# A change to a kernel

A Trainium2 kernel in Tile for eight cores. Each change is traced through the code before it is run; then its result is given, and at the end why.

## The inputs

From the reference program:

~~~python
kernel_name = 'mk_seq_postln_d1_jaxref_r8_d5901f'
_drawn_inputs = setup_float32
def setup_float32(seed: int=0):
    np.random.seed(seed)
    _w = jnp.asarray
    def _L0_attn_setup():
        import jax, jax.numpy as jnp
        import numpy as np
        import math
        B, T, C = (2, 256, 256)
        NH, L = (16, 128)
        key = jax.random.key(0)
        ks = jax.random.split(key, 7)
        s = 0.02
        return {'x': jax.random.normal(ks[0], (B, T, C), dtype=jnp.float32), 'W_lat': jax.random.normal(ks[1], (C, L), dtype=jnp.float32) * s, 'b_lat': jnp.zeros((L,), dtype=jnp.float32), 'W_d': jax.random.normal(ks[2], (C, NH * L), dtype=jnp.float32) * s, 'b_d': jnp.zeros((NH * L,), dtype=jnp.float32), 'W_proj': jax.random.normal(ks[3], (NH * L, C), dtype=jnp.float32) * s, 'b_proj': jnp.zeros((C,), dtype=jnp.float32)}
    _L0_attn_in = _L0_attn_setup()
    def _L0_ffn_setup():
        import jax, jax.numpy as jnp
        import numpy as np
        B, S, D, DFF = (4, 512, 256, 1024)
        CAPACITY_FACTOR = 0.5
        K = int(CAPACITY_FACTOR * S)
        key = jax.random.key(0)
        ks = jax.random.split(key, 5)
        hidden_states = jax.random.normal(ks[0], (B, S, D), dtype=jnp.float32)
        router_weight = jax.random.normal(ks[1], (D,), dtype=jnp.float32) * 0.02
        router_bias = jnp.zeros((1,), dtype=jnp.float32)
        w1 = jax.random.normal(ks[2], (D, DFF), dtype=jnp.float32) * (1.0 / np.sqrt(D))
        b1 = jnp.zeros((DFF,), dtype=jnp.float32)
        w2 = jax.random.normal(ks[3], (DFF, D), dtype=jnp.float32) * (1.0 / np.sqrt(DFF))
        b2 = jnp.zeros((D,), dtype=jnp.float32)
        return {'hidden_states': hidden_states, 'router_weight': router_weight, 'router_bias': router_bias, 'w1': w1, 'b1': b1, 'w2': w2, 'b2': b2}
    _L0_ffn_in = _L0_ffn_setup()
    _d = {'L0_attn_x': _L0_attn_in['x'], 'L0_attn_W_lat': _L0_attn_in['W_lat'], 'L0_attn_b_lat': _L0_attn_in['b_lat'], 'L0_attn_W_d': _L0_attn_in['W_d'], 'L0_attn_b_d': _L0_attn_in['b_d'], 'L0_attn_W_proj': _L0_attn_in['W_proj'], 'L0_attn_b_proj': _L0_attn_in['b_proj'], 'L0_ffn_router_weight': _L0_ffn_in['router_weight'], 'L0_ffn_router_bias': _L0_ffn_in['router_bias'], 'L0_ffn_w1': _L0_ffn_in['w1'], 'L0_ffn_b1': _L0_ffn_in['b1'], 'L0_ffn_w2': _L0_ffn_in['w2'], 'L0_ffn_b2': _L0_ffn_in['b2']}
    _x0 = _d['L0_attn_x']
    _d['L0_attn_x'] = jax.random.normal(jax.random.fold_in(jax.random.key(0), 1), (2, 512, 256), dtype=_x0.dtype)
    del _x0
    return _d
def setup_float32(seed=0):
    import zlib
    import numpy as np
    out = dict(_drawn_inputs(seed))
    spreads = {'L0_attn_b_lat': (0.0, 0.1),
     'L0_attn_b_d': (0.0, 2.0),
     'L0_attn_b_proj': (0.0, 0.1),
     'L0_ffn_b1': (0.0, 0.596),
     'L0_ffn_b2': (0.0, 0.411)}
    factors = {'L0_attn_W_d': 6.639}
    for name, (base, spread) in spreads.items():
        noise = np.random.default_rng([zlib.crc32(name.encode()), seed]).standard_normal(out[name].shape)
        drawn = base * np.exp(spread * noise) if base else spread * noise
        out[name] = jnp.asarray(drawn.astype(out[name].dtype))
    for name, factor in factors.items():
        out[name] = (out[name] * factor).astype(out[name].dtype)
    return out
def setup_inputs():
    return {k: jnp.asarray(v).astype(jnp.bfloat16) for k, v in setup_float32(0).items()}
~~~

## The kernel

This version passes the check below.

~~~python
import math
import ml_dtypes
import numpy as np
import concourse.bass as bass
from concourse import mybir
BF = mybir.dt.bfloat16
F32 = mybir.dt.float32
I32 = mybir.dt.int32
ALU = mybir.AluOpType
ACT = mybir.ActivationFunctionType
SCALE = 1.0 / math.sqrt(128.0)
TINY = float(np.finfo(np.float32).tiny)
EPS = 1e-5
ALL_OK = 0x45800000
SAFE = 1e15
def input_shard_spec():
    return {"L0_attn_x": ("core_a", None, None)}
def kernel(tc, ins, outs):
    nc = tc.nc
    x, w_lat, b_lat = ins["L0_attn_x"], ins["L0_attn_W_lat"], ins["L0_attn_b_lat"]
    w_d, b_d = ins["L0_attn_W_d"], ins["L0_attn_b_d"]
    w_proj, b_proj = ins["L0_attn_W_proj"], ins["L0_attn_b_proj"]
    rw, rb = ins["L0_ffn_router_weight"], ins["L0_ffn_router_bias"]
    w1, b1, w2, b2 = ins["L0_ffn_w1"], ins["L0_ffn_b1"], ins["L0_ffn_w2"], ins["L0_ffn_b2"]
    out = outs[0]
    groups = [list(range(8))]
    NT = 224 + 32 + 6
    tab = np.zeros((8, 128, NT), np.float32)
    s = np.arange(128)[:, None]
    j = np.arange(32)[None, :]
    for pid in range(8):
        c = pid % 4
        tab[pid, :, 96:128] = s == 4 * j + c
        tab[pid, :, 224:256] = (s - 4 * j) <= c
        tab[pid, :, 256] = c
        tab[pid, :, 257:261] = pid // 4
    tab_d = nc.inline_tensor(tab.astype(ml_dtypes.bfloat16).reshape(8 * 128, NT), name="tab")
    eye_d = nc.inline_tensor(np.eye(128, dtype=np.float32).astype(ml_dtypes.bfloat16), name="eye")
    pid_a = nc.scalar.partition_id()
    with (
        tc.manual_schedule(),
        tc.sbuf_pool(name="const", bufs=1) as cp,
        tc.sbuf_pool(name="work", bufs=1) as wp,
        tc.sbuf_pool(name="ring", bufs=2) as rp,
        tc.psum_pool(name="ps", bufs=1) as pp,
    ):
        def bank(name, shape, dt=F32):
            return pp.tile([128] + shape, dt, name=name)
        x_sb = cp.tile([128, 4, 256], BF, name="x_sb")
        nc.sync.dma_start(out=x_sb[:], in_=x[0].rearrange("(k s) d -> s k d", s=128))
        ident = cp.tile([128, 128], BF, name="ident")
        nc.sync.dma_start(out=ident[:], in_=eye_d[:, :])
        wl = cp.tile([128, 2, 128], BF, name="wl")
        nc.sync.dma_start(out=wl[:], in_=w_lat.rearrange("(k p) l -> p k l", p=128))
        tb = cp.tile([128, NT], BF, name="tb")
        nc.scalar.dma_start(out=tb[:], in_=tab_d[bass.ds(pid_a * 128, 128), :])
        brow = cp.tile([32, 128], BF, name="brow")
        nc.gpsimd.dma_start(out=brow[0:16, :], in_=b_d.rearrange("(h l) -> h l", l=128))
        nc.gpsimd.dma_start(out=brow[16:17, :], in_=b_lat.rearrange("(o l) -> o l", o=1))
        wd = cp.tile([128, 2, 2048], BF, name="wd")
        wd_src = w_d.rearrange("(k p) n -> p k n", p=128)
        nc.sync.dma_start(out=wd[:, :, 0:512], in_=wd_src[:, :, 0:512])
        nc.sync.dma_start(out=wd[:, :, 512:1024], in_=wd_src[:, :, 512:1024])
        nc.sync.dma_start(out=wd[:, :, 1024:2048], in_=wd_src[:, :, 1024:2048])
        wpj = cp.tile([128, 16, 256], BF, name="wpj")
        wp_src = w_proj.rearrange("(h p) n -> p h n", p=128)
        nc.sync.dma_start(out=wpj[:, 0:8, :], in_=wp_src[:, 0:8, :])
        nc.sync.dma_start(out=wpj[:, 8:16, :], in_=wp_src[:, 8:16, :])
        w1s = cp.tile([128, 2, 1024], BF, name="w1s")
        nc.sync.dma_start(out=w1s[:], in_=w1.rearrange("(k p) n -> p k n", p=128))
        w2s = cp.tile([128, 8, 256], BF, name="w2s")
        nc.sync.dma_start(out=w2s[:], in_=w2.rearrange("(k p) n -> p k n", p=128))
        def sel(k):
            return tb[:, 96 - 32 * k : 224 - 32 * k]
        mask = tb[:, 224:256]
        dum = cp.tile([128, 512], BF, name="dum")
        nc.vector.memset(dum[:], 0.0)
        d1 = cp.tile([128, 1], F32, name="d1")
        nc.vector.memset(d1[:], 0.0)
        nc.scalar.activation(d1[:], d1[:], ACT.Exp)
        def spin(n, w=512):
            pw = bank("yt", [512])
            for _ in range(n):
                nc.tensor.matmul(pw[:, 0:w], lhsT=dum[:, 0:128], rhs=dum[:, 0:w], start=True, stop=True)
        spin(24, 128)
        ones = cp.tile([128, 128], BF, name="ones")
        nc.vector.memset(ones[:], 1.0)
        kaug = cp.tile([128, 4, 129], BF, name="kaug")
        nc.vector.memset(kaug[:, :, 128:129], 1.0)
        PT = []
        for i in range(2):
            t = cp.tile([128, 4 * 544], BF, name=f"PT{i}")
            (nc.vector if i == 0 else nc.gpsimd).memset(t[:], 0.0)
            PT.append(t)
        rowb = cp.tile([128, 1536], BF, name="rowb")
        nc.gpsimd.memset(rowb[:], 0.0)
        nc.gpsimd.dma_start(out=rowb[0:1, 0:256], in_=b_proj.rearrange("(o l) -> o l", o=1))
        nc.gpsimd.dma_start(out=rowb[0:1, 256:512], in_=b2.rearrange("(o l) -> o l", o=1))
        nc.gpsimd.dma_start(out=rowb[0:1, 512:1536], in_=b1.rearrange("(o l) -> o l", o=1))
        rwb = cp.tile([128, 256], BF, name="rwb")
        nc.gpsimd.dma_start(out=rwb[:], in_=rw.rearrange("(o d) -> o d", o=1).broadcast_to([128, 256]))
        rwm = cp.tile([128, 1], F32, name="rwm")
        rwc = cp.tile([128, 256], F32, name="rwc")
        rbb = cp.tile([128, 1], BF, name="rbb")
        nc.gpsimd.dma_start(out=rbb[:], in_=rb.rearrange("(o d) -> o d", o=1).broadcast_to([128, 1]))
        eye = cp.tile([128, 128], F32, name="eye")
        nc.gpsimd.tensor_copy(eye[:], ident[:])
        tok = wp.tile([128, 4, 128], I32, name="tok")
        nc.gpsimd.iota(tok[:], [[1, 4], [-4, 128]], base=0, channel_multiplier=4)
        tokf = wp.tile([128, 4, 128], F32, name="tokf")
        nc.gpsimd.tensor_copy(tokf[:], tok[:])
        cf = wp.tile([128, 1], F32, name="cf")
        nc.gpsimd.tensor_copy(cf[:], tb[:, 256:257])
        bm = wp.tile([128, 4, 1], I32, name="bm")
        nc.gpsimd.tensor_copy(bm[:], tb[:, 257:261].unsqueeze(2))
        eps_t = wp.tile([128, 4, 128], F32, name="eps_t")
        nc.gpsimd.tensor_scalar(eps_t[:], tokf[:], cf[:, 0:1], TINY, ALU.is_lt, ALU.mult)
        qtok = wp.tile([128, 512], I32, name="qtok")
        nc.gpsimd.iota(qtok[:], [[1, 512]], base=0, channel_multiplier=-4)
        epsc = cp.tile([128, 2], F32, name="epsc")
        nc.gpsimd.memset(epsc[:, 0:1], EPS)
        nc.gpsimd.memset(epsc[:, 1:2], 0.25 * EPS)
        xT = cp.tile([128, 2, 4, 128], BF, name="xT")
        xqT = cp.tile([128, 2, 128], BF, name="xqT")
        for k in range(2):
            px = bank("sA" if k == 0 else "sB", [4, 128], BF)
            for b in range(4):
                nc.tensor.transpose(px[:, b, :], x_sb[:, b, 128 * k : 128 * (k + 1)], ident[:])
            if k == 0:
                nc.scalar.copy(xT[:, k, :, :], px[:])
                pxq = bank("yA", [2, 128])
                for kk in range(2):
                    for b in range(4):
                        nc.tensor.matmul(
                            pxq[:, kk, 32 * b : 32 * b + 32],
                            lhsT=x_sb[:, b, 128 * kk : 128 * (kk + 1)],
                            rhs=tb[:, 96:128],
                            start=True,
                            stop=True,
                        )
                nc.vector.tensor_copy(xqT[:], pxq[:])
            else:
                nc.vector.tensor_copy(xT[:, k, :, :], px[:])
        pb = bank("yB", [32], BF)
        nc.tensor.transpose(pb[:, 0:17], brow[0:17, :], ident[0:17, 0:17])
        bcol = cp.tile([128, 17], F32, name="bcol")
        nc.vector.tensor_copy(bcol[:], pb[:, 0:17])
        qT = cp.tile([128, 16, 128], BF, name="qT")
        def emit_q(g):
            pq = bank("q", [4, 128])
            for hh in range(4):
                h = 4 * g + hh
                for k in range(2):
                    nc.tensor.matmul(
                        pq[:, hh, :], lhsT=wd[:, k, 128 * h : 128 * (h + 1)], rhs=xqT[:, k, :], start=k == 0, stop=k == 1
                    )
            nc.vector.tensor_tensor(
                qT[:, 4 * g : 4 * g + 4, :],
                pq[:],
                bcol[:, 4 * g : 4 * g + 4].unsqueeze(2).broadcast_to([128, 4, 128]),
                ALU.add,
            )
        emit_q(0)
        kT = cp.tile([128, 4, 128], BF, name="kT")
        pk = bank("sC", [4, 128])
        for k in range(2):
            nc.tensor.matmul(pk[:], lhsT=wl[:, k, :], rhs=xT[:, k, :, :], start=k == 0, stop=k == 1)
        for b in range(0, 4, 2):
            nc.scalar.activation(kT[:, b : b + 2, :], pk[:, b : b + 2, :], ACT.Identity, bias=bcol[:, 16:17])
        def emit_s(g):
            q4 = qT[:, 4 * g : 4 * g + 4, :]
            pt = PT[g % 2]
            sA = bank("sA", [4, 128])
            sB = bank("sB", [4, 96])
            sC = bank("sC", [384])
            sC2 = sC[:, 0:256].rearrange("p (h m) -> p h m", h=4)
            sC3 = sC[:, 256:384].rearrange("p (h m) -> p h m", h=4)
            dst = [sA[:], sB[:], sC2, sC3]
            for k in range(4):
                nc.tensor.matmul(dst[k], lhsT=kT[:, k, :], rhs=q4[:, :, 32 * k : 128], start=True, stop=True)
            for k in range(4):
                o = pt[:, 512 * k : 512 * k + 512].rearrange("p (h m) -> p h m", h=4)[:, :, 32 * k : 128]
                nc.scalar.activation(o, dst[k], ACT.Exp, scale=SCALE)
        def emit_mask(g):
            pt = PT[g % 2]
            dg = (
                pt[:].rearrange("p (k w) -> p k w", w=544)[:, :, 0:512].rearrange("p k (h m) -> p k h m", m=128)[:, :, :, 0:32]
            )
            nc.vector.tensor_tensor(dg, dg, mask.unsqueeze(1).unsqueeze(1).broadcast_to([128, 4, 4, 32]), ALU.mult)
        rd = cp.tile([128, 16, 1], F32, name="rd")
        YN = {}
        YT = {}
        def emit_av(g):
            pt = PT[g % 2]
            for half in range(2):
                h0 = 4 * g + 2 * half
                py = bank("yA" if half == 0 else "yB", [2, 129])
                for hh in range(2):
                    for k in range(4):
                        o = 512 * k + 128 * (2 * half + hh)
                        nc.tensor.matmul(py[:, hh, :], lhsT=pt[:, o : o + 128], rhs=kaug[:, k, :], start=k == 0, stop=k == 3)
                nc.vector.reciprocal(rd[:, h0 : h0 + 2, :], py[:, :, 128:129])
                yn = rp.tile([128, 2, 128], BF, name=f"yn{half}")
                nc.vector.tensor_tensor(yn[:], py[:, :, 0:128], rd[:, h0 : h0 + 2, :].broadcast_to([128, 2, 128]), ALU.mult)
                YN[g, half] = yn
        def emit_tr(g):
            yt = rp.tile([128, 4, 128], BF, name="yt")
            YT[g] = yt
            if g == 3:
                for half in range(2):
                    pyt = bank("yt" if half == 0 else "yB", [2, 128], BF)
                    yn = YN.pop((g, half))
                    for hh in range(2):
                        nc.tensor.transpose(pyt[:, hh, :], yn[:, hh, :], ident[:])
                    (nc.scalar.copy if half == 0 else nc.vector.tensor_copy)(yt[:, 2 * half : 2 * half + 2, :], pyt[:])
                return
            pyt = bank("yt", [4, 128], BF)
            for half in range(2):
                yn = YN.pop((g, half))
                for hh in range(2):
                    nc.tensor.transpose(pyt[:, 2 * half + hh, :], yn[:, hh, :], ident[:])
            nc.scalar.copy(yt[:], pyt[:])
        emit_s(0)
        pka = bank("yB", [4, 128], BF)
        for b in range(4):
            nc.tensor.transpose(pka[:, b, :], kT[:, b, :], ident[:])
        nc.vector.tensor_copy(kaug[:, :, 0:128], pka[:])
        emit_q(1)
        po = bank("acc", [256])
        for b in range(4):
            nc.tensor.matmul(po[:], lhsT=sel(b), rhs=x_sb[:, b, :], start=b == 0, stop=False)
        def emit_proj(g):
            yt = YT.pop(g)
            for hh in range(4):
                nc.tensor.matmul(po[:], lhsT=yt[:, hh, :], rhs=wpj[:, 4 * g + hh, :], start=False, stop=g == 3 and hh == 3)
        emit_mask(0)
        for g in range(4):
            if g == 3:
                nc.vector.scalar_tensor_tensor(rwc[:], rwb[:], 1.0 / 256.0, rwb[:], ALU.mult, ALU.bypass, accum_out=rwm[:])
                nc.vector.tensor_scalar(rwc[:], rwb[:], rwm[:, 0:1], None, ALU.subtract)
            if g < 3:
                emit_s(g + 1)
            if g < 2:
                emit_q(g + 2)
            if g > 0:
                emit_tr(g - 1)
            if g < 3:
                emit_mask(g + 1)
            emit_av(g)
            if g > 0:
                emit_proj(g - 1)
        nc.scalar.activation(d1[:], epsc[:, 0:1], ACT.Sqrt)
        emit_tr(3)
        oke = wp.tile([128, 2, 16], BF, name="oke")
        rd2 = rd[:].rearrange("p h o -> p (h o)")
        nc.gpsimd.tensor_scalar(oke[:, 0, :], rd2, 1.0 / SAFE, None, ALU.is_gt)
        nc.gpsimd.tensor_scalar(oke[:, 1, :], rd2, SAFE, None, ALU.is_lt)
        pok = bank("sC", [32])
        nc.tensor.matmul(pok[:], lhsT=ones[:], rhs=oke[:].rearrange("p i h -> p (i h)"), start=True, stop=True)
        okj = wp.tile([128, 32], F32, name="okj")
        okn = wp.tile([128, 1], F32, name="okn")
        nc.scalar.activation(okj[:], pok[:], ACT.Identity, accum_out=okn[:])
        nc.tensor.matmul(po[:], lhsT=ones[:], rhs=rowb[:, 0:256], start=False, stop=False)
        emit_proj(3)
        fs = bank("sA", [512])
        ft = bank("sB", [4, 128], BF)
        fy = bank("sC", [128])
        n_ok = nc.values_load(
            okn[0:1, 0:1].bitcast(I32),
            min_val=0,
            max_val=ALL_OK,
            skip_runtime_bounds_check_because="the bits of a count of 128 x 32 flags",
        )
        with tc.If(n_ok < ALL_OK):
            fm = wp.tile([128, 4, 128], F32, name="fm")
            nc.vector.memset(fm[:], 0.0)
            fe = wp.tile([128, 512], F32, name="fe")
            fp = wp.tile([128, 512], BF, name="fp")
            fpt = wp.tile([128, 4, 128], BF, name="fpt")
            fyt = wp.tile([128, 128], BF, name="fyt")
            fx = wp.tile([128, 4], F32, name="fx")
            nc.vector.tensor_scalar(fe[:], qtok[:], cf[:, 0:1], -1e38, ALU.is_gt, ALU.mult)
            for b in range(4):
                nc.tensor.matmul(po[:], lhsT=sel(b), rhs=x_sb[:, b, :], start=b == 0, stop=False)
            nc.tensor.matmul(po[:], lhsT=ones[:], rhs=rowb[:, 0:256], start=False, stop=True)
            fmf = fm[:].rearrange("p k s -> p (k s)")
            with tc.For_i(0, 16, hint_engines=()) as h:
                q1 = qT[:, bass.ds(h, 1), :].rearrange("p o m -> p (o m)")
                w1h = wpj[:, bass.ds(h, 1), :].rearrange("p o n -> p (o n)")
                nc.tensor.matmul(fs[:], lhsT=q1, rhs=kT[:].rearrange("p k s -> p (k s)"), start=True, stop=True)
                nc.vector.tensor_tensor(fmf, fs[:], fe[:], ALU.add)
                nc.vector.reduce_max(fx[:, 0:1], fmf, axis=mybir.AxisListType.X)
                nc.vector.tensor_scalar(fx[:, 1:2], fx[:, 0:1], -SCALE, None, ALU.mult)
                nc.scalar.activation(fp[:], fmf, ACT.Exp, bias=fx[:, 1:2], scale=SCALE, accum_out=fx[:, 2:3])
                nc.vector.reciprocal(fx[:, 3:4], fx[:, 2:3])
                nc.vector.tensor_scalar(fp[:], fp[:], fx[:, 3:4], None, ALU.mult)
                for b in range(4):
                    nc.tensor.transpose(ft[:, b, :], fp[:, 128 * b : 128 * (b + 1)], ident[:])
                nc.vector.tensor_copy(fpt[:], ft[:])
                for b in range(4):
                    nc.tensor.matmul(fy[:], lhsT=kaug[:, b, 0:128], rhs=fpt[:, b, :], start=b == 0, stop=b == 3)
                nc.vector.tensor_copy(fyt[:], fy[:])
                nc.tensor.matmul(po[:], lhsT=fyt[:], rhs=w1h, start=False, stop=True, skip_group_check=True)
            nc.scalar.activation(d1[:], epsc[:, 0:1], ACT.Sqrt)
        ph = [bank(n, [2, 128]) for n in ("sA", "sB", "sC", "q")]
        for f in range(8):
            nc.tensor.matmul(
                ph[f // 2][:, f % 2, :], lhsT=rowb[:, 512 + 128 * f : 640 + 128 * f], rhs=ones[:], start=f % 2 == 0, stop=False,
                skip_group_check=True,
            )
        pf = bank("yA", [256])
        nc.tensor.matmul(pf[:], lhsT=ones[:], rhs=rowb[:, 256:512], start=True, stop=False)
        spin(3)
        def rstd(var, i, name, between=None):
            v = wp.tile([128, 1], F32, name=name + "_v")
            nc.scalar.activation(v[:], var, ACT.Sqrt, bias=epsc[:, i : i + 1])
            if between:
                between()
            r = wp.tile([128, 1], F32, name=name + "_r")
            nc.vector.reciprocal(r[:], v[:])
            return r
        st = wp.tile([128, 6], F32, name="st")
        nc.vector.bn_stats(st[:], po[:])
        mv = wp.tile([128, 2], F32, name="mv")
        nc.vector.bn_aggr(mv[:], st[:])
        junk = wp.tile([128, 256], F32, name="junk")
        dot = wp.tile([128, 1], F32, name="dot")
        def emit_dot():
            nc.vector.scalar_tensor_tensor(junk[:], po[:], 1.0, rwc[:], ALU.mult, ALU.mult, accum_out=dot[:])
        rs = rstd(mv[:, 1:2], 0, "r1", emit_dot)
        nc.scalar.activation(d1[:], rs[:], ACT.Gelu_apprx_tanh)
        sc = wp.tile([128, 1], F32, name="sc")
        nc.vector.tensor_tensor(sc[:], dot[:], rs[:], ALU.mult)
        allsc = wp.tile([128, 8, 1], F32, name="allsc")
        scw = wp.tile([128, 128], F32, name="scw")
        z = wp.tile([128, 1], F32, name="z")
        with tc.collective(replica_groups=groups, shared_outs=[allsc[:]], sems=1) as cc:
            inc = cc.remote_dma_broadcast_einops(allsc[:], sc[:], remote_sem=cc.sems[0], repeat="R p f -> S p R f")
            nc.gpsimd.tensor_copy(scw[:], sc[:].broadcast_to([128, 128]))
            nc.gpsimd.tensor_scalar(z[:], sc[:], rbb[:, 0:1], 0.5, ALU.add, ALU.mult)
            cc.wait_inc(cc.sems[0], inc, acquire=[allsc[:]])
        x1b = wp.tile([128, 256], BF, name="x1b")
        x1T = wp.tile([128, 2, 128], BF, name="x1T")
        px = bank("yt", [2, 128], BF)
        nc.vector.tensor_scalar(x1b[:], po[:], mv[:, 0:1], rs[:, 0:1], ALU.subtract, ALU.mult)
        for k in range(2):
            nc.tensor.transpose(px[:, k, :], x1b[:, 128 * k : 128 * (k + 1)], ident[:])
        nc.vector.tensor_copy(x1T[:], px[:])
        pr = bank("yB", [128])
        nc.tensor.transpose(pr[:], scw[:], eye[:])
        srow = wp.tile([128, 128], F32, name="srow")
        nc.scalar.copy(srow[:], pr[:])
        h1 = wp.tile([128, 8, 128], BF, name="h1")
        for i in range(4):
            for f in range(2 * i, 2 * i + 2):
                for k in range(2):
                    nc.tensor.matmul(
                        ph[i][:, f % 2, :], lhsT=w1s[:, k, 128 * f : 128 * (f + 1)], rhs=x1T[:, k, :], start=False,
                        stop=k == 1 and f % 2 == 1, skip_group_check=True,
                    )
            nc.scalar.activation(h1[:, 2 * i : 2 * i + 2, :], ph[i][:], ACT.Gelu_apprx_tanh)
        th = wp.tile([128, 1], F32, name="th")
        nc.scalar.activation(th[:], z[:], ACT.Tanh)
        nc.scalar.activation(d1[:], th[:], ACT.Square)
        nc.scalar.activation(d1[:], d1[:], ACT.Sqrt)
        for f in range(6):
            nc.tensor.matmul(pf[:], lhsT=h1[:, f, :], rhs=w2s[:, f, :], start=False, stop=False)
        bsc = wp.tile([128, 4, 1], F32, name="bsc")
        nc.vector.tensor_copy(bsc[:], allsc[:, 0:4, :])
        nc.vector.copy_predicated(bsc[:], bm[:], allsc[:, 4:8, :])
        gt = wp.tile([128, 4, 128], BF, name="gt")
        for r in range(4):
            nc.vector.scalar_tensor_tensor(gt[:, r, :], srow[:], bsc[:, r, :], eps_t[:, r, :], ALU.subtract, ALU.is_lt)
        x1 = wp.tile([128, 256], F32, name="x1")
        nc.vector.tensor_scalar(x1[:], po[:], mv[:, 0:1], rs[:, 0:1], ALU.subtract, ALU.mult)
        pc = bank("yt", [1])
        for r in range(4):
            nc.tensor.matmul(pc[:], lhsT=gt[:, r, :], rhs=ones[:, 0:1], start=r == 0, stop=r == 3)
        for f in range(6, 8):
            nc.tensor.matmul(pf[:], lhsT=h1[:, f, :], rhs=w2s[:, f, :], start=False, stop=f == 7)
        sg = wp.tile([128, 1], F32, name="sg")
        nc.vector.tensor_scalar(sg[:], th[:], 0.25, 0.25, ALU.mult, ALU.add)
        gate = wp.tile([128, 1], F32, name="gate")
        nc.vector.tensor_scalar(gate[:], pc[:], 256.0, sg[:, 0:1], ALU.is_lt, ALU.mult)
        x2 = wp.tile([128, 256], F32, name="x2")
        nc.vector.scalar_tensor_tensor(x2[:], pf[:], gate[:, 0:1], x1[:], ALU.mult, ALU.add)
        st2 = wp.tile([128, 6], F32, name="st2")
        nc.vector.bn_stats(st2[:], x2[:])
        mv2 = wp.tile([128, 2], F32, name="mv2")
        nc.vector.bn_aggr(mv2[:], st2[:])
        rs2 = rstd(mv2[:, 1:2], 1, "r2")
        mine = wp.tile([128, 256], BF, name="mine")
        nc.vector.tensor_scalar(mine[:], x2[:], mv2[:, 0:1], rs2[:, 0:1], ALU.subtract, ALU.mult)
        every = wp.tile([128, 8, 256], BF, name="every")
        with tc.collective(replica_groups=groups, shared_outs=[every[:]], sems=1) as cc:
            inc = cc.remote_dma_broadcast_einops(every[:], mine[:], remote_sem=cc.sems[0], repeat="R p f -> S p R f")
            cc.wait_inc(cc.sems[0], inc, acquire=[every[:]])
        for b in range(2):
            eng = nc.sync if b == 0 else nc.scalar
            eng.dma_start(
                out=out[b].rearrange("(p c) d -> p (c d)", c=4), in_=every[:, 4 * b : 4 * b + 4, :].rearrange("p c d -> p (c d)")
            )
~~~

## The check

Each version is built for the chip and then run in the instruction-level simulator with its race detector on. The run must end, and the outputs must be finite and agree with the reference within bounds. A version can fail by a data race, a semaphore race, a deadlock, NaN or inf, wrong values, a read of memory that it has not written, or a refusal by the build. The simulator fills memory that was never written with NaN and refuses most reads of bytes that still belong to an earlier tile. Tile gives a tile its slot at its first write; tiles of one tag take their slots in the order in which the code first writes them, while other ready work may be reordered; a deadlock over slots is found when the kernel is built.

## Change 1, to the kernel above

~~~diff
--- before.py
+++ after.py
@@ -3,6 +3,7 @@
 import numpy as np
 import concourse.bass as bass
 from concourse import mybir
+from concourse.libnrt import PhysicalAddress, get_dma_mask_from_physical, logical_to_physical_core_id
 BF = mybir.dt.bfloat16
 F32 = mybir.dt.float32
 I32 = mybir.dt.int32
@@ -391,12 +392,28 @@
         rs2 = rstd(mv2[:, 1:2], 1, "r2")
         mine = wp.tile([128, 256], BF, name="mine")
         nc.vector.tensor_scalar(mine[:], x2[:], mv2[:, 0:1], rs2[:, 0:1], ALU.subtract, ALU.mult)
-        every = wp.tile([128, 8, 256], BF, name="every")
-        with tc.collective(replica_groups=groups, shared_outs=[every[:]], sems=1) as cc:
-            inc = cc.remote_dma_broadcast_einops(every[:], mine[:], remote_sem=cc.sems[0], repeat="R p f -> S p R f")
-            cc.wait_inc(cc.sems[0], inc, acquire=[every[:]])
-        for b in range(2):
-            eng = nc.sync if b == 0 else nc.scalar
-            eng.dma_start(
-                out=out[b].rearrange("(p c) d -> p (c d)", c=4), in_=every[:, 4 * b : 4 * b + 4, :].rearrange("p c d -> p (c d)")
-            )
+        halves = [slice(0, 64), slice(64, 128)]
+        every = [wp.tile([128, 8, 256], BF, name=f"every{i}") for i in range(2)]
+        outs_here = [every[i][p, :, :] for i, p in enumerate(halves)]
+        with tc.collective(replica_groups=groups, shared_outs=outs_here, sems=2) as cc:
+            for arm in tc.SwitchCoreId([mybir.EngineType.Pool], n=128):
+                first = arm.logical - arm.logical % 8
+                phys = [logical_to_physical_core_id(first + r, arm.node_id_4) for r in range(8)]
+                mask = [get_dma_mask_from_physical(p, phys[0]) for p in phys]
+                r = arm.logical % 8
+                dst = PhysicalAddress.from_phys(phys[0], node_id=arm.node_id_4)
+                for i, p in enumerate(halves):
+                    cc.remote_dma(
+                        every[i][p, r, :],
+                        mine[p, :],
+                        remote_sem=cc.sems[i],
+                        pid=dst.pnc,
+                        routing_id=dst.rid,
+                        dma_engine_mask=mask[r],
+                    )
+                if r == 0:
+                    for i in range(2):
+                        cc.wait_inc(cc.sems[i], sum(m.bit_count() for m in mask), acquire=[outs_here[i]])
+        o = out.rearrange("b (p c) d -> p b (c d)", c=4)
+        for i, p in enumerate(halves):
+            nc.sync.dma_start(out=o[p, :, :], in_=every[i][p, :, :].rearrange("p (b c) d -> p b (c d)", b=2))
~~~

### Trace

1. The diff, in order.
   - Import hunk: `PhysicalAddress`, `get_dma_mask_from_physical` and `logical_to_physical_core_id` come in.
   - Tile hunk: `every` [128, 8, 256] becomes `every0` and `every1` of the same shape, tags of `wp` (bufs=1). `halves` are partitions 0:64 and 64:128, and `outs_here` holds one half of each tile.
   - Collective hunk: `sems=2`. The broadcast becomes a Pool switch over 128 core ids with two `cc.remote_dma` per arm, and `cc.wait_inc` only under `if r == 0:`.
   - Output hunk: two DMAs, split by batch over the sync and scalar queues, become two on `nc.sync`, split by partition half.

2. Space. One tile of 8 x 256 x 2 = 4096 bytes per partition becomes two, so growth is 4096 bytes. The largest constants are `wd` 8192, `wpj` 8192, the two PT tiles 8704 together, `w1s` and `w2s` 4096 each, `qT` 4096 and `rowb` 3072. Const and work together stay under 100 KiB, against the roughly 208 KiB usable per partition that the Trainium skill's "SBUF — State Buffer" gives. No refusal for space here.

3. Shapes of the sends. For i=0, `every[0][0:64, r, :]` is [64, 256] and `mine[0:64, :]` is [64, 256]. For i=1 both cover partitions 64:128. Dim 0 steps one row on both sides, and the later dim stays inside the row. Both sides are SBUF and bf16, so no cast arises. The shapes agree.

4. Destination by rank. `first = arm.logical - arm.logical % 8`, so logical core 0 has r=0, core 3 has r=3 and core 7 has r=7, all with first=0. `phys` holds eight entries. `dst` is built from `phys[0]` for every r, and no loop over destinations exists. So:
   - r=0 writes column 0 of both tiles on rank 0;
   - r=3 writes column 3 of both tiles on rank 0;
   - r=7 writes column 7 of both tiles on rank 0.
   
   Sixteen remote writes in all land on rank 0. None lands on ranks 1 to 7.

5. Could two of those sixteen overlap on rank 0? Column r has byte offset 512 r, running from 0 to 3584 + 512 = 4096, and the halves lie in different tiles. The eight columns of a half are disjoint, so the writes do not collide.

6. Semaphores on rank 0. `cc.sems[0]` receives the eight sends of half 0, and `cc.sems[1]` the eight of half 1. The wait is `sum(m.bit_count() for m in mask)`, where `mask[r]` is the mask handed to the send of rank r. If each selected engine posts one increment, the sum is exactly the total of all eight sends, and only the full total satisfies it. Increments of one half do not enter the other half's semaphore. The Trainium skill's "DMA: Bandwidth & Descriptors" says that only the full count means that all data landed; here the wait asks for the full count. Whether a remote send posts once per mask bit is decided inside `cc.remote_dma`, whose lines are left out. Ranks 1 to 7 get no increments and execute no wait, so no wait starves there.

7. Source. `mine` is written whole by the Vector `tensor_scalar` over 128 partitions and 256 columns before the collective. Both partition ranges are covered, and the Pool sends depend on that write through the tile. After it nothing writes `mine`, so a late read by a send is harmless.

8. The removed block. The old `cc.wait_inc(cc.sems[0], inc, acquire=[every[:]])` ran on every core, after a broadcast whose pattern `repeat="R p f -> S p R f"` delivered all eight rows to every core. With it go, on ranks 1 to 7, both the arrival of the data and the wait for it. Is there a replacement on those ranks? In the r=3 arm the code runs two sends and then skips the `if`. Nothing else between there and the output writes `every0` or `every1`: no memset, no copy and no local write. The send from rank 3 names `every[i][p, 3, :]`, but its `pid` and `routing_id` point at rank 0, so rank 3's own copy of that column is also untouched.

9. The reads. The last loop stands outside the switch and outside any rank condition: `nc.sync.dma_start(out=o[p, :, :], in_=every[i][p, :, :]...)`. All eight cores execute it. On rank 0, `every[0][0:64]` holds 8 columns of 256 values and all were acquired. On rank 1, `every[0][0:64, 0:8, :]` is 64 x 2048 elements with no writer, and `every[1][64:128]` likewise. The same holds on ranks 2 to 7. Each of these DMAs reads 4096 bytes per partition that nothing has written and stores them in that core's `out`.

10. Could the tile's bytes on ranks 1 to 7 have been filled by something earlier? The tags `every0` and `every1` occur once, in a pool with bufs=1 and separate tags, so no earlier tile of those tags exists. The bytes are the simulator's NaN fill, or refused bytes if anything held them earlier. Neither gives valid values.

11. Output mapping on rank 0. `out.rearrange("b (p c) d -> p b (c d)", c=4)` gives [128, 2, 1024]. `every[i][p]` with `"p (b c) d -> p b (c d)"`, b=2, gives [64, 2, 1024]. Column 4b + c goes to batch b, token 4p + c. The old code placed `every[:, 4b:4b+4, :]` at batch b in the same order, and both halves together cover all 128 partitions. Rank 0's output would be complete.

12. Does the check look at ranks 1 to 7? `input_shard_spec` shards only `x`, and the passing code writes the whole output on every core, so each core is expected to hold a full result. The harness lines that choose which core's output is compared are left out. Even if only rank 0 were compared, the reads of step 9 still happen on seven cores, and the check names a read of unwritten memory as a failure in itself.

13. Weighing. Disjoint columns and a full-count wait close the race and semaphore questions on rank 0, and space is ample. The certain fault, on every schedule, is the unconditional output DMA on ranks 1 to 7 reading `every0` and `every1`, which only rank 0 receives. It should be met as a read of never-written memory, and would otherwise show as NaN in those cores' outputs. The remaining chance of a pass lies in a check that looks only at rank 0 and tolerates such a copy.

Verdict before the run: it reads memory that it has not written, or goes out of bounds (chance of passing: 32 in 100).

### Result

The version read memory that it had not written, or went out of bounds.

~~~text
concourse.bass_interp.WorkerFailure: Worker process crashed during simulation: 2 (exit code 1), 3 (exit code 1), 4 (exit code 1), 5 (exit code 1), 6 (exit code 1), 7 (exit code 1)
Worker 2 raised RuntimeError: Attempt to read data for sbuf tensor every0_654 (id: 87) accessed memory that's uninitialized
(The other workers' errors are in this exception's `raised`, and on stderr.)
~~~

## Trying a fix

Steps 8 and 9 found this: workers 2 to 7 fail, and worker 2's text names `every0`, read by the output DMA. Workers 1 and 8 are not listed. Every rank needs all eight rows and its own wait, since every rank still writes the full `out`.

~~~diff
--- before.py
+++ after.py
@@ -400,19 +400,19 @@
                 first = arm.logical - arm.logical % 8
                 phys = [logical_to_physical_core_id(first + r, arm.node_id_4) for r in range(8)]
-                mask = [get_dma_mask_from_physical(p, phys[0]) for p in phys]
+                mask = [[get_dma_mask_from_physical(p, q) for q in phys] for p in phys]
                 r = arm.logical % 8
-                dst = PhysicalAddress.from_phys(phys[0], node_id=arm.node_id_4)
-                for i, p in enumerate(halves):
-                    cc.remote_dma(
-                        every[i][p, r, :],
-                        mine[p, :],
-                        remote_sem=cc.sems[i],
-                        pid=dst.pnc,
-                        routing_id=dst.rid,
-                        dma_engine_mask=mask[r],
-                    )
-                if r == 0:
-                    for i in range(2):
-                        cc.wait_inc(cc.sems[i], sum(m.bit_count() for m in mask), acquire=[outs_here[i]])
+                for d in range(8):
+                    dst = PhysicalAddress.from_phys(phys[d], node_id=arm.node_id_4)
+                    for i, p in enumerate(halves):
+                        cc.remote_dma(
+                            every[i][p, r, :],
+                            mine[p, :],
+                            remote_sem=cc.sems[i],
+                            pid=dst.pnc,
+                            routing_id=dst.rid,
+                            dma_engine_mask=mask[r][d],
+                        )
+                for i in range(2):
+                    cc.wait_inc(cc.sems[i], sum(m[r].bit_count() for m in mask), acquire=[outs_here[i]])
         o = out.rearrange("b (p c) d -> p b (c d)", c=4)
         for i, p in enumerate(halves):
~~~

Each rank now receives eight disjoint columns per half and acquires both halves before its output DMAs. Its count sums, over the senders, the masks aimed at that rank. The sends per arm rise from 2 to 16, and no tile grows. The risks are a mask function that is not valid for every pair, increments that differ from the bit counts, and a limit on queued sends. They leave a pass likelier than a failure. Chance of passing: 73 in 100.

The patched version passed the check.

The run confirms that the reads of `every0` and `every1` now have data; it was not run on a chip. The patch cures the fault on every rank, but gives up sending to one core: 16 sends per arm replace 2. In change 1, after the join, the output reads already waited for the largest announced count. What ranks 1 to 7 lacked was the data.

## Why change 1 failed

The check itself states the deciding rule: memory that nothing has written may not be read. Before the change, the broadcast with `repeat="R p f -> S p R f"` filled all of `every` on each core, and `acquire=[every[:]]` made the output reads wait for it, so DMAs that ran on all eight cores were safe. A wait alone fills nothing; each core that reads the buffer needs something that writes those bytes there.

The trace in hindsight. The forecast of the trace was right. Step 9, with step 4's sixteen writes to rank 0, decided it. Step 6 says ranks 1 to 7 "execute no wait"; in fact `cc.wait_inc` by default executes nothing on rank 0 either, and later accesses of the acquired buffers wait, so after the join they wait for the largest count over the arms, padded in the other arms. Its "get no increments" holds only for the remote sends, since the join pads the count on ranks 1 to 7. Step 8 makes the same slip: the old `cc.wait_inc` only declared a count for later accesses of `every`, and on ranks 1 to 7 the wait is not gone, since the output reads still wait for the padded count. Step 6's count per mask bit rested on left-out lines; the patched version's pass fits it in the simulator. Steps 9 and 13 put the bad read on rank 7 as well; the message lists only workers 2 to 7, and nothing printed tells why worker 8 is missing. Step 12's doubt about which core's output is compared stays open, because the patched version gives every core a full result.

To carry over. When a broadcast to all cores becomes sends to fewer cores, check every unconditional read of the receiving buffer on the cores that no longer receive, and ask who writes those bytes there.
